# A change to a kernel

A Trainium2 kernel in raw Bass. Each change is traced through the code before it is run; then its result is given, and at the end why.

## The inputs

The reference program's inputs, by name, type and shape:

~~~text
x: float32 [3125, 64]
src: int32 [100000]
dst: int32 [100000]
edge_attr_32: float32 [100000, 32]
edge_attr_64: float32 [100000, 64]
edge_attr_9: float32 [100000, 9]
edge_weight: float32 [100000]
L0_gnn_Wq: float32 [64, 128]
L0_gnn_Cqk: float32 [64, 9, 128]
L0_gnn_Cv: float32 [64, 9, 128]
L0_gnn_k_w1: float32 [64, 64]
L0_gnn_k_b1: float32 [64]
L0_gnn_k_w2: float32 [64, 128]
L0_gnn_k_b2: float32 [128]
L0_gnn_v_w1: float32 [64, 64]
L0_gnn_v_b1: float32 [64]
L0_gnn_v_w2: float32 [64, 128]
L0_gnn_v_b2: float32 [128]
L0_gnn_W_out: float32 [128, 64]
L0_gnn_W_self: float32 [64, 64]
L0_gnn_gamma: float32 [64]
L0_gnn_beta: float32 [64]
L1_gnn_W_w: float32 [64, 64]
L1_gnn_W_b: float32 [64]
L1_gnn_attn_w: float32 [128, 4]
L1_gnn_attn_b: float32 [4]
L1_gnn_decay_rate: float32 [1]
L1_gnn_proj_w: float32 [256, 64]
L1_gnn_proj_b: float32 [64]
L1_gnn_ln_g: float32 [64]
L1_gnn_ln_b: float32 [64]
L2_gnn_W1: float32 [3, 64, 64]
L2_gnn_W2: float32 [3, 64, 64]
L2_gnn_gamma: float32 [3, 64]
L2_gnn_beta: float32 [3, 64]
L2_gnn_eps: float32 [3]
L3_gnn_W_msg1: float32 [160, 128]
L3_gnn_b_msg1: float32 [128]
L3_gnn_g_msg: float32 [128]
L3_gnn_be_msg: float32 [128]
L3_gnn_W_msg2: float32 [128, 128]
L3_gnn_b_msg2: float32 [128]
L3_gnn_W_upd1: float32 [192, 128]
L3_gnn_b_upd1: float32 [128]
L3_gnn_g_upd: float32 [128]
L3_gnn_be_upd: float32 [128]
L3_gnn_W_upd2: float32 [128, 64]
L3_gnn_b_upd2: float32 [64]
~~~

## The kernel

This version passes the check below. Parts that the changes do not touch are left out, as marked.

~~~python
from contextlib import ExitStack
import numpy as np
import concourse.bass as bass
from concourse import mybir
F32 = mybir.dt.float32
I32 = mybir.dt.int32
ALU = mybir.AluOpType
ACT = mybir.ActivationFunctionType
AX_X = mybir.AxisListType.X
P = 128
N, D, E = 3125, 64, 100000
NB = 25
NP = P * NB
PV = N // NB
SC = 512
CH = SC // P
T = 2 * -(-E // (2 * SC))
# ... lines 18 to 22 left out
HEADS1 = 4
# ... lines 24 to 26 left out
W1 = HEADS1 * D + HEADS1
# ... lines 28 to 34 left out
    def at(self, n):
        return n + self.base
    def passed(self, n):
        self.base += n
def known_ge(t, k):
    return t >= k if isinstance(t, int) else True
def known_lt(t, k):
    return t < k if isinstance(t, int) else True
def run_steps(eng, body, steps, before=0, after=0, first=4):
# ... lines 44 to 50 left out
def build(nc, a, out):
    with ExitStack() as top:
# ... lines 53 to 66 left out
        bank = [top.enter_context(nc.psum_tensor(f"bank{i}", [P, 512], F32)) for i in range(8)]
        names = {}
        def S(name):
            if name not in names:
                names[name] = Sem(nc, top, name)
            return names[name]
        ident = sb(top, "ident", [P, P])
# ... lines 74 to 125 left out
        def turn(jobs):
# ... lines 127 to 132 left out
            with nc.Block() as block:
                @block.tensor
                def _(pe):
                    for k, (src, dst, w, back, g, n) in enumerate(work):
                        if k >= 2:
                            pe.wait_ge(emptied.h, emptied.at(k - 1))
                        for j in range(n):
                            if back:
                                mm = nc.tensor.transpose(bank[k % 2][:, j * w:(j + 1) * w],
                                                         src[:, (g + j) * P:(g + j + 1) * P], ident[0:w, 0:w])
                            else:
                                mm = nc.tensor.transpose(bank[k % 2][0:w, j * P:(j + 1) * P],
# ... lines 145 to 157 left out
        def product_T(terms, m, dst, func=ACT.Copy):
            made, emptied = S("turned"), S("emptied")
            cuts = [(c, min(512, NP - c)) for c in range(0, NP, 512)]
            with nc.Block() as block:
                @block.tensor
                def _(pe):
                    for k, (c, n) in enumerate(cuts):
                        if k >= 2:
                            pe.wait_ge(emptied.h, emptied.at(k - 1))
                        for j, (lhsT, rhs) in enumerate(terms):
                            mm = nc.tensor.matmul(bank[k % 2][0:m, 0:n], lhsT, rhs[:, c:c + n],
# ... lines 169 to 177 left out
        def product_rows(terms, w, dst, bias=None):
# ... lines 179 to 181 left out
            with nc.Block() as block:
                @block.tensor
                def _(pe):
                    for k, (g, n) in enumerate(cuts):
                        if k >= 2:
                            pe.wait_ge(emptied.h, emptied.at(k - 1))
                        for b in range(n):
                            for j, (tform, weights) in enumerate(terms):
                                mm = nc.tensor.matmul(bank[k % 2][:, b * w:(b + 1) * w],
# ... lines 191 to 264 left out
        def prepare():
            ZW = EP * D // P // 16
            with ExitStack() as ctx:
# ... lines 268 to 278 left out
                before = sb(ctx, "before", [P, 2, NB])
# ... lines 280 to 293 left out
                with nc.Block() as block:
# ... lines 295 to 365 left out
                    def _(sp):
# ... lines 367 to 375 left out
                        sp.dma_start(rows1[EP:EP + 1, :], zero[0:1, 0:W1]).then_inc(sent.h, 16)
# ... lines 377 to 388 left out
        def gather_step(pool, t, par, i, what, steps, idx_in, slots_free, gathered):
            if not (known_ge(t, 0) and known_lt(t, steps)):
# ... lines 391 to 395 left out
            nc.gpsimd.sem_inc(S("pool_turn").h, 1)
            for dst, table, index in what(par):
                nc.gpsimd.indirect_dma_start(out=dst, out_offset=None, in_=table,
                                             in_offset=bass.IndirectOffsetOnAxis(ap=index, axis=0)
                                             ).then_inc(gathered[par].h, 16)
        def edges(d, t):
            return d[bass.ds(t * SC, SC)]
        def layer0_edges():
            with ExitStack() as ctx:
# ... lines 405 to 412 left out
                gx = sb(ctx, "gx", [P, 2, CH, 2 * D])
# ... lines 414 to 426 left out
                pd = sb(ctx, "pd", [P, 2, 2 * SC])
                pv = sb(ctx, "pv", [P, SC])
                num = sb(ctx, "num", [P, 2, SC])
                den = sb(ctx, "den", [P, 2, SC])
# ... lines 431 to 441 left out
                idx_in, ef_in, sh_in, rst_in = ([S(f"{n}{j}") for j in range(2)] for n in ("idx_in", "feat_in", "sh_in", "rst_in"))
                gathered, stored = ([S(f"{n}{j}") for j in range(2)] for n in ("gathered", "stored"))
                xT, qT, h_ps, hid_ok, wk_ps, wk_ok, wv_ps, wv_ok = (S(n) for n in (
                    "xT", "qT", "h_ps", "hid_ok", "wk_ps", "wk_ok", "wv_ps", "wv_ok"))
                z_ok, k_ps, v_ps, kw_ok, qk_ok, s_ps, mx_ok, arg_ok = (S(n) for n in (
                    "z_ok", "k_ps", "v_ps", "kw_ok", "qk_ok", "s_ps", "mx_ok", "arg_ok"))
                pd_ok, val_ok, pv_ok, scanned, o_ps, o_ok, tmp_ok, sub_ok = (S(n) for n in (
                    "pd_ok", "val_ok", "pv_ok", "scanned", "o_ps", "o_ok", "tmp_ok", "sub_ok"))
                def gathers(par):
                    for j in range(CH):
                        yield gx[:, par, j, :], tab_dup, idx[:, par, j:j + 1]
                    for j in range(CH):
                        yield gq[:, par, j, :], tab_q, idx[:, par, CH + j:CH + j + 1]
                with nc.Block() as block:
                    @block.sync
                    def _(sp):
                        def body(t, par, i):
                            if known_lt(t, T):
                                if known_ge(t, 2):
                                    sp.wait_ge(gathered[par].h, gathered[par].at(i * (16 * 2 * CH)))
# ... lines 462 to 469 left out
                                if known_ge(t, 2):
                                    sp.wait_ge(arg_ok.h, arg_ok.at(t - 1))
                                sp.dma_start(rst[:, par, :], edges(reset_add, t).partition_broadcast(P)).then_inc(rst_in[par].h, 16)
                            if known_ge(t, 3):
                                u = t - 3
                                sp.wait_ge(o_ok.h, o_ok.at(u + 1))
# ... lines 476 to 481 left out
                    def _(pool):
                        run_steps(pool, lambda t, par, i: gather_step(pool, t, par, i, gathers, T, idx_in, (xT, qT), gathered), T)
                    @block.tensor
                    def _(pe):
                        def heads_in(t, par, i):
# ... lines 487 to 490 left out
                            pe.wait_ge(gathered[par].h, gathered[par].at((i + 1) * (16 * 2 * CH)))
                            if known_ge(t, 1):
                                pe.wait_ge(z_ok.h, z_ok.at(t))
                            for c in range(CH):
                                mm = nc.tensor.transpose(bX[:, c * P:(c + 1) * P], gx[:, par, c, :], ident[:])
                            mm.then_inc(xT.h, 1)
                        def queries_in(t, par, i):
                            if known_ge(t, 1):
                                pe.wait_ge(qk_ok.h, qk_ok.at(t))
                            for c in range(CH):
                                mm = nc.tensor.transpose(bQ[:, c * P:(c + 1) * P], gq[:, par, c, :], ident[:])
                            mm.then_inc(qT.h, 1)
                        def contract(bankx, coef, par, pairs_of):
                            for j in pairs_of:
                                n = P if j < ZPAIRS - 1 else D
                                mm = nc.tensor.matmul(bankx[:], coef[0:n, j, :], z[0:n, par, j, :],
                                                      start=(j == 0), stop=(j == ZPAIRS - 1))
                            return mm
                        def body(t, par, i):
                            nxt = (t + 1, 1 - par, i + par)
                            mid = known_ge(t, 0) and known_lt(t, T)
                            if mid:
                                pe.wait_ge(hid_ok.h, hid_ok.at(t + 1))
                                if isinstance(t, int) and t == 1:
                                    pe.wait_ge(wv_ok.h, wv_ok.at(1))
                                if known_ge(t, 2):
                                    pe.wait_ge(o_ok.h, o_ok.at(t - 1))
                                nc.tensor.matmul(bW[:], w2[0:D, :], hid[0:D, par, :], start=True, stop=True).then_inc(wk_ps.h, 1)
                            if known_lt(t, T - 1):
                                heads_in(*nxt)
                            if mid:
                                pe.wait_ge(wk_ok.h, wk_ok.at(t + 1))
                                nc.tensor.matmul(bW[:], w2[D:P, :], hid[D:P, par, :], start=True, stop=True).then_inc(wv_ps.h, 1)
# ... lines 524 to 526 left out
                                contract(bK, ck, par, range(ZPAIRS)).then_inc(k_ps.h, 1)
                            if known_ge(t, 1):
                                pe.wait_ge(scanned.h, scanned.at(2 * t))
                                if known_ge(t, 2):
                                    pe.wait_ge(o_ok.h, o_ok.at(t - 1))
                                if mid:
                                    pe.wait_ge(wv_ok.h, wv_ok.at(t + 1))
                                for c in range(CH):
                                    nc.tensor.transpose(bO[:, c * P:(c + 1) * P], num[:, 1 - par, c * P:(c + 1) * P], ident[:])
                                for c in range(CH):
                                    mm = nc.tensor.transpose(bW[:, c * P:(c + 1) * P], den[:, 1 - par, c * P:(c + 1) * P], ident[:])
                                mm.then_inc(o_ps.h, 1)
                            if mid:
# ... lines 540 to 542 left out
                                pe.wait_ge(qk_ok.h, qk_ok.at(t + 1))
                                if known_ge(t, 1):
                                    pe.wait_ge(arg_ok.h, arg_ok.at(t))
                                nc.tensor.matmul(bS[:], headsum[:], qk[:], start=True, stop=True).then_inc(s_ps.h, 1)
                                contract(bV, cv, par, range(2, ZPAIRS)).then_inc(v_ps.h, 1)
                            if known_lt(t, T - 1):
# ... lines 549 to 551 left out
                    def _(act):
                        def body(t, par, i):
                            mid = known_ge(t, 0) and known_lt(t, T)
                            if mid:
                                act.wait_ge(wk_ps.h, wk_ps.at(t + 1))
# ... lines 557 to 559 left out
                            if known_lt(t, T - 1):
                                act.wait_ge(h_ps.h, h_ps.at(t + 2))
                                if known_ge(t, 1):
                                    act.wait_ge(wv_ps.h, wv_ps.at(t))
                                nc.scalar.activation(hid[:, 1 - par, :], bH[:], ACT.Relu, bias=b1[:]).then_inc(hid_ok.h, 1)
                            if mid:
                                act.wait_ge(wv_ps.h, wv_ps.at(t + 1))
# ... lines 567 to 569 left out
                            if known_ge(t, 1):
                                act.wait_ge(o_ps.h, o_ps.at(t))
                                if known_ge(t, 3):
                                    act.wait_ge(stored[1 - par].h, stored[1 - par].at((i - 1 + par) * 16))
                                nc.scalar.activation(o[:, 1 - par, :, 0:P], bO[:].rearrange("p (c w) -> p c w", w=P), ACT.Copy)
                                nc.scalar.activation(o[:, 1 - par, :, P:W0], bW[:].rearrange("p (c h r) -> p c h r", c=CH, h=HEADS0)[:, :, :, 0],
                                                     ACT.Copy).then_inc(o_ok.h, 1)
                            if mid:
                                act.wait_ge(arg_ok.h, arg_ok.at(t + 1))
                                if known_ge(t, 2):
                                    act.wait_ge(scanned.h, scanned.at(2 * (t - 1)))
                                nc.scalar.activation(pd[:, par, :], arg[:, par, :], ACT.Exp).then_inc(pd_ok.h, 1)
                        run_steps(act, body, T, before=1, after=1)
                    @block.vector
                    def _(dve):
                        nc.vector.memset(mx[:, 1, :], -BIG).then_inc(tmp_ok.h, 1)
                        nc.vector.memset(num[:, 1, :], 0.0).then_inc(tmp_ok.h, 1)
                        nc.vector.memset(den[:, 1, :], 0.0).then_inc(tmp_ok.h, 1)
                        dve.wait_ge(tmp_ok.h, tmp_ok.at(3))
                        tmp_ok.passed(3)
                        def body(t, par, i):
                            old = 1 - par
                            mid = known_ge(t, 0) and known_lt(t, T)
                            if known_lt(t, T - 1):
                                dve.wait_ge(xT.h, xT.at(t + 2))
                                dve.wait_ge(sh_in[old].h, sh_in[old].at((i + par + 1) * 32))
                                if known_ge(t, 1):
                                    dve.wait_ge(v_ps.h, v_ps.at(t))
# ... lines 598 to 601 left out
                            if known_ge(t, 1):
                                dve.wait_ge(pd_ok.h, pd_ok.at(t))
                                dve.wait_ge(val_ok.h, val_ok.at(t))
                                nc.vector.tensor_tensor(pv[:], pd[:, old, 0:SC], val[:, old, :], ALU.mult).then_inc(pv_ok.h, 1)
                                if known_ge(t, 3):
                                    dve.wait_ge(o_ps.h, o_ps.at(t - 2))
                                nc.vector.tensor_tensor_scan(den[:, old, :], pd[:, old, SC:2 * SC], pd[:, old, 0:SC],
                                                             den[:, par, SC - 1:SC], ALU.mult, ALU.add).then_inc(scanned.h, 1)
                                dve.wait_ge(pv_ok.h, pv_ok.at(t))
                                nc.vector.tensor_tensor_scan(num[:, old, :], pd[:, old, SC:2 * SC], pv[:],
                                                             num[:, par, SC - 1:SC], ALU.mult, ALU.add).then_inc(scanned.h, 1)
                            if mid:
                                dve.wait_ge(k_ps.h, k_ps.at(t + 1))
# ... lines 615 to 620 left out
                                nc.vector.tensor_tensor(qk[:], kw[:], bQ[:], ALU.mult).then_inc(qk_ok.h, 1)
# ... lines 622 to 624 left out
                                nc.vector.tensor_tensor_scan(mx[:, par, 1:SC + 1], rst[:, par, :], bS[:],
                                                             mx[:, old, SC:SC + 1], ALU.add, ALU.max).then_inc(mx_ok.h, 1)
                                dve.wait_ge(mx_ok.h, mx_ok.at(t + 1))
                                nc.vector.tensor_tensor(arg[:, par, SC:2 * SC], mx[:, par, 0:SC], rst[:, par, :], ALU.add).then_inc(sub_ok.h, 1)
                                nc.vector.tensor_tensor(arg[:, par, 0:SC], bS[:], mx[:, par, 1:SC + 1], ALU.subtract)
                                dve.wait_ge(sub_ok.h, sub_ok.at(t + 1))
                                nc.vector.tensor_tensor(arg[:, par, SC:2 * SC], arg[:, par, SC:2 * SC], mx[:, par, 1:SC + 1],
                                                        ALU.subtract).then_inc(arg_ok.h, 1)
                                dve.wait_ge(v_ps.h, v_ps.at(t + 1))
                                dve.wait_ge(wv_ok.h, wv_ok.at(t + 1))
                                nc.vector.tensor_tensor(val[:, par, :], wv[:], bV[:], ALU.mult).then_inc(val_ok.h, 1)
                        run_steps(dve, body, T, before=1, after=1)
                for j in range(2):
                    for s, n in ((idx_in, 16), (ef_in, 16), (sh_in, 32), (rst_in, 16), (gathered, 32 * CH), (stored, 16)):
                        s[j].passed(n * T2)
                for s in (xT, qT, h_ps, hid_ok, wk_ps, wk_ok, wv_ps, wv_ok, z_ok, k_ps, v_ps, kw_ok, qk_ok, s_ps,
                          mx_ok, arg_ok, pd_ok, val_ok, pv_ok, o_ps, o_ok, sub_ok):
                    s.passed(T)
                scanned.passed(2 * T)
        def layer1_edges():
            with ExitStack() as ctx:
                aw = sb(ctx, "aw", [P, HEADS1])
                lw = sb(ctx, "lw", [P, P])
                ab = sb(ctx, "ab", [P, 1])
                pick = sb(ctx, "pick1", [P, HEADS1])
                spread = sb(ctx, "spread1", [P, 2, P])
                idx = sb(ctx, "idx1", [P, 2, 2 * CH], I32)
                gx = sb(ctx, "gx1", [P, 2, CH, 2 * D])
                pair = sb(ctx, "pair1", [P, 2, SC])
                xs = sb(ctx, "xs1", [P, 2, SC])
                rst = sb(ctx, "rst1", [P, 2, SC])
                dec = sb(ctx, "dec1", [P, 2, SC])
                lr = sb(ctx, "lr1", [P, SC])
                sc = sb(ctx, "sc1", [P, SC])
                mx = sb(ctx, "mx1", [P, 2, SC + 1])
                run = sb(ctx, "run1", [P, SC])
                gap = sb(ctx, "gap1", [P, 2, SC])
                arg = sb(ctx, "arg1", [P, 2 * SC])
                pd = sb(ctx, "pd1", [P, 2, 2 * SC])
                pv = sb(ctx, "pv1", [P, 2, SC])
                num = sb(ctx, "num1", [P, 2, 2, SC])
                den = sb(ctx, "den1", [P, 2, SC])
                o = sb(ctx, "o1", [P, 2, CH, W1])
                load_all([(aw[0:D, :], a["attn_w"][D:2 * D, :]), (aw[D:P, :], a["attn_w"][0:D, :]), (pick[:], a["pick1"]),
                          (spread[:], a["spread1"].rearrange("r (g m) -> r g m", g=2))]
                         + [(ab[32 * h:32 * (h + 1), :], a["attn_b"][h:h + 1].partition_broadcast(32)) for h in range(HEADS1)])
                bA, bL, bP0, bD0, bP1, bD1, bO0, bO1 = bank
                idx_in, rst_in, dec_in, gathered, stored = ([S(f"{n}{j}") for j in range(2)] for n in (
# ... lines 673 to 680 stand in the diff
                    for j in range(CH):
                        yield gx[:, par, j, 0:D], tab_row, idx[:, par, CH + j:CH + j + 1]
                with nc.Block() as block:
                    @block.sync
                    def _(sp):
                        def body(t, par, i):
                            if known_lt(t, T):
                                if known_ge(t, 2):
                                    sp.wait_ge(gathered[par].h, gathered[par].at(i * (32 * CH)))
                                sp.dma_start(idx[:, par, :], a["idx"][bass.ds(t, 1)].rearrange("t p j -> p (t j)")).then_inc(idx_in[par].h, 16)
                                if known_ge(t, 2):
                                    sp.wait_ge(lr_ok.h, lr_ok.at(t - 1))
                                sp.dma_start(dec[:, par, :], edges(decay_row, t).partition_broadcast(P)).then_inc(dec_in[par].h, 16)
                                if known_ge(t, 2):
                                    sp.wait_ge(sub_ok.h, sub_ok.at(t - 1))
                                sp.dma_start(rst[:, par, :], edges(reset_add, t).partition_broadcast(P)).then_inc(rst_in[par].h, 16)
                            if known_ge(t, 4):
                                u = t - 4
                                sp.wait_ge(o_ok.h, o_ok.at(u + 1))
                                sp.dma_start(rows1[bass.ds(u * SC, SC), :].rearrange("(c p) w -> p c w", p=P),
                                             o[:, par, :, :]).then_inc(stored[par].h, 16)
                        run_steps(sp, body, T, after=4)
                        for j in range(2):
                            sp.wait_ge(stored[j].h, stored[j].at(16 * T2))
                    @block.gpsimd
                    def _(pool):
                        run_steps(pool, lambda t, par, i: gather_step(pool, t, par, i, gathers, T, idx_in, (aT,), gathered), T)
# ... lines 708 to 757 stand in the diff
                                if known_ge(t, 2):
                                    act.wait_ge(pv_ok.h, pv_ok.at(t - 1))
                                nc.scalar.activation(xs[0:D, par, :], pair[D:P, par, :], ACT.Copy)
                                nc.scalar.activation(xs[D:P, par, :], pair[D:P, par, :], ACT.Copy).then_inc(xs_ok.h, 1)
                            if known_lt(t, T - 1):
                                act.wait_ge(aT.h, aT.at(t + 2))
# ... lines 764 to 778 stand in the diff
                                    act.wait_ge(pd_ok.h, pd_ok.at(t))
                                nc.scalar.activation(arg[:, 0:SC], gap[:, par, :], ACT.Relu, scale=-1.0).then_inc(arg_ok.h, 1)
# ... lines 781 to 789 stand in the diff
                        for h in range(HEADS1):
                            ins = nc.vector.tensor_copy(lw[:, 32 * h:32 * (h + 1)], aw[:, h:h + 1].to_broadcast([P, 32]))
                        ins.then_inc(tmp_ok.h, 1)
                        nc.vector.memset(mx[:, 1], -BIG).then_inc(tmp_ok.h, 1)
                        nc.vector.memset(num[:, 1], 0.0).then_inc(tmp_ok.h, 1)
                        nc.vector.memset(den[:, 1], 0.0).then_inc(tmp_ok.h, 1)
# ... lines 796 to 807 stand in the diff
                                nc.vector.scalar_tensor_tensor(out=lr[:], in0=bL[:], scalar=ab[:], in1=dec[:, par, :],
                                                               op0=ALU.add, op1=ALU.mult).then_inc(lr_ok.h, 1)
                                nc.vector.tensor_copy(mx[:, par, 0:1], mx[:, old, SC:SC + 1])
                                dve.wait_ge(lr_ok.h, lr_ok.at(t + 1))
                                nc.vector.scalar_tensor_tensor(out=sc[:], in0=lr[:], scalar=0.2, in1=lr[:],
                                                               op0=ALU.mult, op1=ALU.max).then_inc(sc_ok.h, 1)
                                dve.wait_ge(rst_in[par].h, rst_in[par].at((i + 1) * 16))
                                dve.wait_ge(sc_ok.h, sc_ok.at(t + 1))
                                nc.vector.tensor_tensor_scan(mx[:, par, 1:SC + 1], rst[:, par, :], sc[:],
                                                             mx[:, old, SC:SC + 1], ALU.add, ALU.max).then_inc(mx_ok.h, 1)
# ... lines 818 to 831 stand in the diff
                        run_steps(dve, body, T, after=1)
                tmp_ok.passed(4)
# ... lines 834 to 840 stand in the diff
        def layer2_edges(layer):
            with ExitStack() as ctx:
                idx = sb(ctx, f"idx2_{layer}", [P, 2, 2 * CH], I32)
                gx = sb(ctx, f"gx2_{layer}", [P, 2, CH, 2 * D])
                keep = sb(ctx, f"keep2_{layer}", [P, 2, SC])
                sums = sb(ctx, f"sums2_{layer}", [P, 2, SC])
                o = sb(ctx, f"o2_{layer}", [P, 2, CH, 2 * D])
                idx_in, keep_in, gathered, stored = ([S(f"{n}{j}") for j in range(2)] for n in (
                    "idx_in", "rst_in", "gathered", "stored"))
                xT, scanned, o_ps, o_ok, tmp_ok = (S(n) for n in ("xT", "scanned", "o_ps", "o_ok", "tmp_ok"))
                def gathers(par):
                    for j in range(CH):
                        for half in range(2):
                            yield gx[:, par, j, half * D:(half + 1) * D], tab_row, idx[:, par, half * CH + j:half * CH + j + 1]
                with nc.Block() as block:
                    @block.sync
                    def _(sp):
                        def body(t, par, i):
                            if known_lt(t, T2):
                                if known_ge(t, 2):
                                    sp.wait_ge(gathered[par].h, gathered[par].at(i * (32 * CH)))
                                sp.dma_start(idx[:, par, :], a["idx_halves"][bass.ds(t, 1)].rearrange("t p j -> p (t j)")).then_inc(idx_in[par].h, 16)
                                if known_ge(t, 2):
                                    sp.wait_ge(scanned.h, scanned.at(t - 1))
                                sp.dma_start(keep[0:D, par, :], edges(keep_mul, t).partition_broadcast(D)).then_inc(keep_in[par].h, 16)
                                sp.dma_start(keep[D:P, par, :], edges(keep_mul, t + T2).partition_broadcast(D)).then_inc(keep_in[par].h, 16)
                            if known_ge(t, 3):
                                u = t - 3
                                sp.wait_ge(o_ok.h, o_ok.at(u + 1))
                                sp.dma_start(rows2[bass.ds(u * SC, SC), :].rearrange("(c p) w -> p c w", p=P),
                                             o[:, 1 - par, :, :]).then_inc(stored[1 - par].h, 16)
                        run_steps(sp, body, T2, after=3)
                        for j in range(2):
                            sp.wait_ge(stored[j].h, stored[j].at(8 * T2))
                    @block.gpsimd
                    def _(pool):
                        run_steps(pool, lambda t, par, i: gather_step(pool, t, par, i, gathers, T2, idx_in, (xT,), gathered), T2)
                    @block.tensor
                    def _(pe):
                        def body(t, par, i):
                            if known_lt(t, T2):
                                pe.wait_ge(gathered[par].h, gathered[par].at((i + 1) * (32 * CH)))
                                if known_ge(t, 2):
                                    pe.wait_ge(scanned.h, scanned.at(t - 1))
                                for c in range(CH):
                                    mm = nc.tensor.transpose(bank[par][:, c * P:(c + 1) * P], gx[:, par, c, :], ident[:])
                                mm.then_inc(xT.h, 1)
                            if known_ge(t, 1):
                                pe.wait_ge(scanned.h, scanned.at(t))
                                if known_ge(t, 3):
                                    pe.wait_ge(o_ok.h, o_ok.at(t - 2))
                                for c in range(CH):
                                    mm = nc.tensor.transpose(bank[3 - par][:, c * P:(c + 1) * P], sums[:, 1 - par, c * P:(c + 1) * P], ident[:])
                                mm.then_inc(o_ps.h, 1)
                        run_steps(pe, body, T2, after=1)
                    @block.vector
                    def _(dve):
                        nc.vector.memset(sums[:, 1, :], 0.0).then_inc(tmp_ok.h, 1)
                        dve.wait_ge(tmp_ok.h, tmp_ok.at(1))
                        def body(t, par, i):
                            dve.wait_ge(xT.h, xT.at(t + 1))
                            dve.wait_ge(keep_in[par].h, keep_in[par].at((i + 1) * 32))
                            if known_ge(t, 2):
                                dve.wait_ge(o_ps.h, o_ps.at(t - 1))
                            if known_ge(t, 1):
                                dve.wait_ge(scanned.h, scanned.at(t))
                            nc.vector.tensor_tensor_scan(sums[:, par, :], keep[:, par, :], bank[par][:],
                                                         sums[:, 1 - par, SC - 1:SC], ALU.mult, ALU.add).then_inc(scanned.h, 1)
                        run_steps(dve, body, T2)
                    @block.scalar
                    def _(act):
                        def body(t, par, i):
                            act.wait_ge(o_ps.h, o_ps.at(t + 1))
                            if known_ge(t, 2):
                                act.wait_ge(stored[par].h, stored[par].at(i * 16))
                            nc.scalar.activation(o[:, par, :, :], bank[2 + par][:].rearrange("p (c w) -> p c w", w=P),
                                                 ACT.Copy).then_inc(o_ok.h, 1)
                        run_steps(act, body, T2)
                tmp_ok.passed(1)
                for j in range(2):
                    for s, n in ((idx_in, 16), (keep_in, 32), (gathered, 32 * CH), (stored, 16)):
                        s[j].passed(n * T2 // 2)
                for s in (xT, scanned, o_ps, o_ok):
                    s.passed(T2)
        def layer3_edges():
            EF = 32
            with ExitStack() as ctx:
# ... lines 928 to 933 left out
                gx = sb(ctx, "gx3", [P, 2, CH, 2 * D])
# ... lines 935 to 937 left out
                pair = sb(ctx, "pair3", [P, 2, SC])
# ... lines 939 to 948 left out
                with nc.Block() as block:
                    @block.vector
                    def _(dve):
# ... lines 952 to 958 left out
                        chain(dve, nc.vector.memset(pair[D:P, 1, :], 0.0))
                bA, bH, bT, bO = (bank[2 * k:2 * k + 2] for k in range(4))
                idx_in, ea_in, hold_in, keep_in, dst_in, gathered, stored = ([S(f"{n}{j}") for j in range(2)] for n in (
                    "idx_in", "feat_in", "hold_in", "rst_in", "sh_in", "gathered", "stored"))
                aT, src_ok, dst_ok, h_ps, sq_ok, ssum_ok, var_ok, rstd_ok, nrm_ok = (S(n) for n in (
                    "xT", "hid_ok", "z_ok", "h_ps", "wk_ok", "v_ps", "wv_ok", "pd_ok", "kw_ok"))
                t_ps, si_ok, scanned, o_ps, o_ok = (S(n) for n in ("k_ps", "pv_ok", "scanned", "o_ps", "o_ok"))
                def gathers(par):
                    for j in range(CH):
                        yield gx[:, par, j, 0:D], tab_row, idx[:, par, j:j + 1]
                with nc.Block() as block:
                    @block.sync
                    def _(sp):
                        def body(t, par, i):
                            old = 1 - par
                            if known_lt(t, T - 1):
                                if known_ge(t, 1):
                                    sp.wait_ge(gathered[old].h, gathered[old].at((i + par) * (16 * CH)))
                                sp.dma_start(idx[:, old, :], a["idx"][bass.ds(t + 1, 1)].rearrange("t p j -> p (t j)")).then_inc(idx_in[old].h, 16)
                                if known_ge(t, 1):
                                    sp.wait_ge(aT.h, aT.at(t))
                                    nc.sync.sem_inc(S("sp_turn").h, 1)
                                sp.dma_start(gx[:, old, :, D:2 * D], dst_first[bass.ds(t * SC + SC, SC), :].rearrange("(c p) w -> p c w", p=P)
                                             ).then_inc(dst_in[old].h, 16)
                                if known_ge(t, 1):
                                    sp.wait_ge(dst_ok.h, dst_ok.at(t))
                                    nc.sync.sem_inc(S("sp_turn").h, 1)
                                sp.dma_start(hold[D:P, old, :], edges(keep_mul, t + 1).partition_broadcast(D)).then_inc(hold_in[old].h, 16)
                            if known_ge(t, 0) and known_lt(t, T):
                                if known_ge(t, 2):
                                    sp.wait_ge(h_ps.h, h_ps.at(t - 1))
                                    nc.sync.sem_inc(S("sp_turn").h, 1)
                                sp.dma_start(ea[0:EF, par, :], a["ea"][:, bass.ds(t * SC, SC)]).then_inc(ea_in[par].h, 16)
                            if known_ge(t, 3):
                                u = t - 3
                                if known_ge(t, 5):
                                    sp.wait_ge(scanned.h, scanned.at(t - 4))
                                sp.dma_start(keep[:, old, :], edges(keep_mul, u).partition_broadcast(P)).then_inc(keep_in[old].h, 16)
                            if known_ge(t, 5):
                                u = t - 5
                                sp.wait_ge(o_ok.h, o_ok.at(u + 1))
# ... lines 1000 to 1002 left out
                        for u in (T - 2, T - 1):
                            sp.wait_ge(o_ok.h, o_ok.at(u + 1))
# ... lines 1005 to 1009 left out
                    def _(pool):
                        def body(t, par, i):
                            old = 1 - par
                            gather_step(pool, t, par, i, gathers, T, idx_in, (aT,), gathered)
# ... lines 1014 to 1020 left out
                    def _(pe):
                        def body(t, par, i):
                            old = 1 - par
                            if known_lt(t, T - 1):
                                pe.wait_ge(gathered[old].h, gathered[old].at((i + par + 1) * (16 * CH)))
# ... lines 1026 to 1029 left out
                                for c in range(CH):
                                    mm = nc.tensor.transpose(bA[old][:, c * P:(c + 1) * P], gx[:, old, c, :], ident[:])
                                mm.then_inc(aT.h, 1)
                            if known_ge(t, 2) and known_lt(t, T + 2):
# ... lines 1034 to 1036 left out
                                for c in range(CH):
                                    mm = nc.tensor.transpose(bT[par][:, c * P:(c + 1) * P], nrm[:, par, c * P:(c + 1) * P], ident[:])
                                mm.then_inc(t_ps.h, 1)
                            if known_ge(t, 0) and known_lt(t, T):
# ... lines 1041 to 1045 left out
                                for c in range(CH):
                                    cut_c = slice(c * P, (c + 1) * P)
                                    nc.tensor.matmul(bH[par][:, cut_c], pair[:, par, cut_c], wab[:], start=True, stop=False)
                                    mm = nc.tensor.matmul(bH[par][:, cut_c], ea[:, par, cut_c], wc[:], start=False, stop=True)
                                mm.then_inc(h_ps.h, 1)
                            if known_ge(t, 3):
                                pe.wait_ge(scanned.h, scanned.at(t - 2))
                                if known_ge(t, 5):
                                    pe.wait_ge(o_ok.h, o_ok.at(t - 4))
                                for c in range(CH):
                                    mm = nc.tensor.transpose(bO[old][:, c * P:(c + 1) * P], sums[:, old, c * P:(c + 1) * P], ident[:])
                                mm.then_inc(o_ps.h, 1)
                        run_steps(pe, body, T, before=1, after=3, first=6)
                    @block.scalar
                    def _(act):
                        def body(t, par, i):
                            old = 1 - par
                            if known_ge(t, 1) and known_lt(t, T + 1):
# ... lines 1064 to 1067 left out
                            if known_ge(t, 4):
                                act.wait_ge(o_ps.h, o_ps.at(t - 3))
                                if known_ge(t, 6):
                                    act.wait_ge(stored[par].h, stored[par].at((i - 2) * 16))
                                nc.scalar.activation(o[:, par, :, :], bO[par][:].rearrange("p (c w) -> p c w", w=P), ACT.Copy).then_inc(o_ok.h, 1)
                            if known_lt(t, T - 1):
                                act.wait_ge(aT.h, aT.at(t + 2))
                                if known_ge(t, 1):
                                    act.wait_ge(h_ps.h, h_ps.at(t))
                                nc.scalar.activation(pair[0:D, old, :], bA[old][0:D, :], ACT.Copy).then_inc(src_ok.h, 1)
                            if known_ge(t, 2) and known_lt(t, T + 2):
                                act.wait_ge(t_ps.h, t_ps.at(t - 1))
                                if known_ge(t, 4):
                                    act.wait_ge(scanned.h, scanned.at(t - 3))
# ... lines 1082 to 1084 left out
                    def _(dve):
                        def body(t, par, i):
                            old = 1 - par
                            if known_ge(t, 2) and known_lt(t, T + 2):
# ... lines 1089 to 1094 left out
                            if known_ge(t, 1) and known_lt(t, T + 1):
# ... lines 1096 to 1101 left out
                            if known_lt(t, T - 1):
                                dve.wait_ge(aT.h, aT.at(t + 2))
# ... lines 1104 to 1108 left out
                                nc.vector.tensor_tensor_scan(pair[D:P, old, :], hold[D:P, old, :], bA[old][D:P, :],
                                                             pair[D:P, par, SC - 1:SC], ALU.mult, ALU.add).then_inc(dst_ok.h, 1)
                            if known_ge(t, 3):
                                dve.wait_ge(si_ok.h, si_ok.at(t - 2))
                                dve.wait_ge(keep_in[old].h, keep_in[old].at((i + par - 1) * 16))
                                if known_ge(t, 5):
                                    dve.wait_ge(o_ps.h, o_ps.at(t - 4))
                                if known_ge(t, 4):
                                    dve.wait_ge(scanned.h, scanned.at(t - 3))
                                nc.vector.tensor_tensor_scan(sums[:, old, :], keep[:, old, :], si[:, old, :],
                                                             sums[:, par, SC - 1:SC], ALU.mult, ALU.add).then_inc(scanned.h, 1)
                        run_steps(dve, body, T, before=1, after=3, first=6)
                for j in range(2):
                    for s, n in ((idx_in, 16), (ea_in, 16), (hold_in, 16), (keep_in, 16), (dst_in, 16), (gathered, 16 * CH), (stored, 16)):
                        s[j].passed(n * T2)
                for s in (aT, src_ok, dst_ok, h_ps, sq_ok, ssum_ok, var_ok, rstd_ok, nrm_ok, t_ps, si_ok, scanned, o_ps, o_ok):
# ... lines 1125 to 1309 left out
    before = np.concatenate([np.full(1, -1, dst.dtype), dst[:-1]])
# ... lines 1311 to 1350 left out
~~~

## The check

Each version is built for the chip and then run in the instruction-level simulator with its race detector on. The run must end, and the outputs must be finite and agree with the reference within bounds. A version can fail by a data race, a semaphore race, a deadlock, NaN or inf, wrong values, a read of memory that it has not written, or a refusal by the build. The simulator fills memory that was never written with NaN and refuses most reads of bytes that still belong to an earlier tile.

## Change 1, to the kernel above

~~~diff
--- before.py
+++ after.py
@@ -673,8 +673,8 @@
                     "idx_in", "rst_in", "feat_in", "gathered", "stored"))
                 aT, pair_ok, xs_ok, l_ps, lr_ok, sc_ok, mx_ok, sub_ok, arg_ok, gap_ok = (S(n) for n in (
                     "xT", "hid_ok", "wk_ok", "s_ps", "wv_ok", "kw_ok", "mx_ok", "sub_ok", "arg_ok", "val_ok"))
-                pd_ok, f_ps, pv_ok, den_ok, scanned, o_ps, o_ok, tmp_ok = (S(n) for n in (
-                    "pd_ok", "k_ps", "pv_ok", "qk_ok", "scanned", "o_ps", "o_ok", "tmp_ok"))
+                pd_ok, p_ps, d_ps, pv_ok, den_ok, scanned, den_ps, dn_ok, o_ps, o_ok, tmp_ok = (S(n) for n in (
+                    "pd_ok", "k_ps", "v_ps", "pv_ok", "qk_ok", "scanned", "wk_ps", "wv_ps", "o_ps", "o_ok", "tmp_ok"))
                 def gathers(par):
                     for j in range(CH):
                         yield gx[:, par, j, D:2 * D], tab_row, idx[:, par, j:j + 1]
@@ -708,50 +708,54 @@
                     @block.tensor
                     def _(pe):
                         pe.wait_ge(tmp_ok.h, tmp_ok.at(1))
-                        def turn_in(t, par, i):
-                            pe.wait_ge(gathered[par].h, gathered[par].at((i + 1) * (32 * CH)))
-                            if known_ge(t, 1):
-                                pe.wait_ge(pair_ok.h, pair_ok.at(t))
-                            for c in range(CH):
-                                mm = nc.tensor.transpose(bA[:, c * P:(c + 1) * P], gx[:, par, c, :], ident[:])
-                            mm.then_inc(aT.h, 1)
                         def body(t, par, i):
                             old = 1 - par
-                            if known_ge(t, 0) and known_lt(t, T):
-                                pe.wait_ge(pair_ok.h, pair_ok.at(t + 1))
-                                if isinstance(t, int) and t in (1, 2):
-                                    pe.wait_ge(lr_ok.h, lr_ok.at(t))
-                                if known_ge(t, 3):
-                                    pe.wait_ge(o_ok.h, o_ok.at(t - 2))
-                                nc.tensor.matmul(bL[:], lw[:], pair[:, par, :], start=True, stop=True).then_inc(l_ps.h, 1)
-                            if known_ge(t, 1) and known_lt(t, T + 1):
-                                pe.wait_ge(pd_ok.h, pd_ok.at(t))
-                                if known_ge(t, 2):
-                                    pe.wait_ge(scanned.h, scanned.at(2 * (t - 1)))
-                                for g, bp, bd in ((0, bP0, bD0), (1, bP1, bD1)):
-                                    nc.tensor.matmul(bp[:], spread[:, g, :], pd[:, old, 0:SC], start=True, stop=True)
-                                    mm = nc.tensor.matmul(bd[:], spread[:, g, :], pd[:, old, SC:2 * SC], start=True, stop=True)
-                                mm.then_inc(f_ps.h, 1)
                             if known_lt(t, T - 1):
-                                turn_in(t + 1, old, i + par)
+                                pe.wait_ge(gathered[old].h, gathered[old].at((i + par + 1) * (32 * CH)))
+                                if known_ge(t, 0):
+                                    pe.wait_ge(pair_ok.h, pair_ok.at(t + 1))
+                                for c in range(CH):
+                                    mm = nc.tensor.transpose(bA[:, c * P:(c + 1) * P], gx[:, old, c, :], ident[:])
+                                mm.then_inc(aT.h, 1)
                             if known_ge(t, 2):
-                                pe.wait_ge(scanned.h, scanned.at(2 * (t - 1)))
                                 pe.wait_ge(den_ok.h, den_ok.at(t - 1))
                                 if known_lt(t, T):
                                     pe.wait_ge(lr_ok.h, lr_ok.at(t + 1))
+                                for c in range(CH):
+                                    mm = nc.tensor.matmul(bL[:, c * HEADS1:(c + 1) * HEADS1], den[:, par, c * P:(c + 1) * P], pick[:],
+                                                          start=True, stop=True)
+                                mm.then_inc(den_ps.h, 1)
+                                pe.wait_ge(scanned.h, scanned.at(2 * (t - 1)))
                                 if known_ge(t, 3):
                                     pe.wait_ge(o_ok.h, o_ok.at(t - 2))
-                                for c in range(CH):
-                                    nc.tensor.matmul(bL[:, c * HEADS1:(c + 1) * HEADS1], den[:, par, c * P:(c + 1) * P], pick[:],
-                                                     start=True, stop=True)
                                 for g, b in ((0, bO0), (1, bO1)):
                                     for c in range(CH):
                                         mm = nc.tensor.transpose(b[:, c * P:(c + 1) * P], num[:, par, g, c * P:(c + 1) * P], ident[:])
                                 mm.then_inc(o_ps.h, 1)
+                            if known_lt(t, T - 1):
+                                pe.wait_ge(pair_ok.h, pair_ok.at(t + 2))
+                                if known_ge(t, 0):
+                                    pe.wait_ge(lr_ok.h, lr_ok.at(t + 1))
+                                if known_ge(t, 2):
+                                    pe.wait_ge(dn_ok.h, dn_ok.at(t - 1))
+                                nc.tensor.matmul(bL[:], lw[:], pair[:, old, :], start=True, stop=True).then_inc(l_ps.h, 1)
+                            if known_ge(t, 0) and known_lt(t, T):
+                                pe.wait_ge(pd_ok.h, pd_ok.at(t + 1))
+                                if known_ge(t, 1):
+                                    pe.wait_ge(pv_ok.h, pv_ok.at(t))
+                                for g, bp in ((0, bP0), (1, bP1)):
+                                    mm = nc.tensor.matmul(bp[:], spread[:, g, :], pd[:, par, 0:SC], start=True, stop=True)
+                                mm.then_inc(p_ps.h, 1)
+                                for g, bd in ((0, bD0), (1, bD1)):
+                                    if known_ge(t, 1):
+                                        pe.wait_ge(scanned.h, scanned.at(2 * t - 1 + g))
+                                    mm = nc.tensor.matmul(bd[:], spread[:, g, :], pd[:, par, SC:2 * SC], start=True, stop=True)
+                                mm.then_inc(d_ps.h, 1)
                         run_steps(pe, body, T, before=1, after=2)
                     @block.scalar
                     def _(act):
                         def body(t, par, i):
+                            old = 1 - par
                             mid = known_ge(t, 0) and known_lt(t, T)
                             if mid:
                                 act.wait_ge(pair_ok.h, pair_ok.at(t + 1))
@@ -764,15 +768,13 @@
                                 if known_ge(t, 1):
                                     act.wait_ge(l_ps.h, l_ps.at(t))
                                     act.wait_ge(xs_ok.h, xs_ok.at(t))
-                                nc.scalar.activation(pair[:, 1 - par, :], bA[:], ACT.Copy).then_inc(pair_ok.h, 1)
+                                nc.scalar.activation(pair[:, old, :], bA[:], ACT.Copy).then_inc(pair_ok.h, 1)
                             if known_ge(t, 2):
-                                act.wait_ge(o_ps.h, o_ps.at(t - 1))
+                                act.wait_ge(den_ps.h, den_ps.at(t - 1))
                                 if known_ge(t, 4):
                                     act.wait_ge(stored[par].h, stored[par].at((i - 1) * 16))
-                                nc.scalar.activation(o[:, par, :, 2 * P:W1], bL[:, 0:CH * HEADS1].rearrange("p (c w) -> p c w", w=HEADS1), ACT.Copy)
-                                for g, b in ((0, bO0), (1, bO1)):
-                                    ins = nc.scalar.activation(o[:, par, :, g * P:(g + 1) * P], b[:].rearrange("p (c w) -> p c w", w=P), ACT.Copy)
-                                ins.then_inc(o_ok.h, 1)
+                                nc.scalar.activation(o[:, par, :, 2 * P:W1], bL[:, 0:CH * HEADS1].rearrange("p (c w) -> p c w", w=HEADS1),
+                                                     ACT.Copy).then_inc(dn_ok.h, 1)
                             if mid:
                                 act.wait_ge(gap_ok.h, gap_ok.at(t + 1))
                                 if known_ge(t, 1):
@@ -781,9 +783,14 @@
                                 nc.scalar.activation(arg[:, SC:2 * SC], gap[:, par, :], ACT.Relu).then_inc(arg_ok.h, 1)
                                 act.wait_ge(arg_ok.h, arg_ok.at(2 * t + 2))
                                 if known_ge(t, 2):
-                                    act.wait_ge(f_ps.h, f_ps.at(t - 1))
+                                    act.wait_ge(d_ps.h, d_ps.at(t - 1))
                                     act.wait_ge(den_ok.h, den_ok.at(t - 1))
                                 nc.scalar.activation(pd[:, par, :], arg[:], ACT.Exp, scale=-1.0).then_inc(pd_ok.h, 1)
+                            if known_ge(t, 2):
+                                act.wait_ge(o_ps.h, o_ps.at(t - 1))
+                                for g, b in ((0, bO0), (1, bO1)):
+                                    ins = nc.scalar.activation(o[:, par, :, g * P:(g + 1) * P], b[:].rearrange("p (c w) -> p c w", w=P), ACT.Copy)
+                                ins.then_inc(o_ok.h, 1)
                         run_steps(act, body, T, before=1, after=2)
                     @block.vector
                     def _(dve):
@@ -796,12 +803,6 @@
                         dve.wait_ge(tmp_ok.h, tmp_ok.at(4))
                         def body(t, par, i):
                             old = 1 - par
-                            if known_ge(t, 1):
-                                dve.wait_ge(pd_ok.h, pd_ok.at(t))
-                                if known_ge(t, 3):
-                                    dve.wait_ge(o_ps.h, o_ps.at(t - 2))
-                                nc.vector.tensor_tensor_scan(den[:, old, :], pd[:, old, SC:2 * SC], pd[:, old, 0:SC],
-                                                             den[:, par, SC - 1:SC], ALU.mult, ALU.add).then_inc(den_ok.h, 1)
                             if known_ge(t, 0) and known_lt(t, T):
                                 dve.wait_ge(l_ps.h, l_ps.at(t + 1))
                                 dve.wait_ge(dec_in[par].h, dec_in[par].at((i + 1) * 16))
@@ -818,14 +819,24 @@
                                 dve.wait_ge(mx_ok.h, mx_ok.at(t + 1))
                                 nc.vector.tensor_tensor(run[:], mx[:, par, 0:SC], rst[:, par, :], ALU.add).then_inc(sub_ok.h, 1)
                                 dve.wait_ge(sub_ok.h, sub_ok.at(t + 1))
+                                if known_ge(t, 2):
+                                    dve.wait_ge(arg_ok.h, arg_ok.at(2 * (t - 1)))
                                 nc.vector.tensor_tensor(gap[:, par, :], sc[:], run[:], ALU.subtract).then_inc(gap_ok.h, 1)
                             if known_ge(t, 1):
-                                dve.wait_ge(f_ps.h, f_ps.at(t))
+                                dve.wait_ge(pd_ok.h, pd_ok.at(t))
+                                if known_ge(t, 3):
+                                    dve.wait_ge(o_ps.h, o_ps.at(t - 2))
+                                nc.vector.tensor_tensor_scan(den[:, old, :], pd[:, old, SC:2 * SC], pd[:, old, 0:SC],
+                                                             den[:, par, SC - 1:SC], ALU.mult, ALU.add).then_inc(den_ok.h, 1)
+                                dve.wait_ge(p_ps.h, p_ps.at(t))
                                 dve.wait_ge(xs_ok.h, xs_ok.at(t))
+                                if known_ge(t, 2):
+                                    dve.wait_ge(scanned.h, scanned.at(2 * (t - 1)))
                                 for g, bp in ((0, bP0), (1, bP1)):
                                     ins = nc.vector.tensor_tensor(pv[:, g, :], bp[:], xs[:, old, :], ALU.mult)
                                 ins.then_inc(pv_ok.h, 1)
                                 dve.wait_ge(pv_ok.h, pv_ok.at(t))
+                                dve.wait_ge(d_ps.h, d_ps.at(t))
                                 for g, bd in ((0, bD0), (1, bD1)):
                                     nc.vector.tensor_tensor_scan(num[:, old, g, :], bd[:], pv[:, g, :],
                                                                  num[:, par, g, SC - 1:SC], ALU.mult, ALU.add).then_inc(scanned.h, 1)
@@ -834,7 +845,7 @@
                 for j in range(2):
                     for s, n in ((idx_in, 16), (dec_in, 16), (rst_in, 16), (gathered, 32 * CH), (stored, 16)):
                         s[j].passed(n * T2)
-                for s in (aT, pair_ok, xs_ok, l_ps, lr_ok, sc_ok, mx_ok, sub_ok, gap_ok, pd_ok, f_ps, pv_ok, den_ok, o_ps, o_ok):
+                for s in (aT, pair_ok, xs_ok, l_ps, lr_ok, sc_ok, mx_ok, sub_ok, gap_ok, pd_ok, p_ps, d_ps, pv_ok, den_ok, den_ps, dn_ok, o_ps, o_ok):
                     s.passed(T)
                 scanned.passed(2 * T)
                 arg_ok.passed(2 * T)
~~~

### Trace

1. The diff, in order.
   - Semaphores: `f_ps` becomes `p_ps` ("k_ps") and `d_ps` ("v_ps"). `den_ps` ("wk_ps") and `dn_ok` ("wv_ps") are new.
   - PE: the body is reordered to bA turn, den matmul into bL, num turns into bO0/bO1, logits into bL one step ahead, then bP and bD.
   - ACT, part 1: `old` is added. The single o block splits into a bL copy (`dn_ok`) before the gap work and bO copies (`o_ok`) after the exp.
   - ACT, part 2: the pd guard is now `d_ps` instead of `f_ps`.
   - DVE: the den scan moves after gap. `arg_ok`, `scanned` and `d_ps` waits are added.
   - Tail: the `passed` list is extended.

2. Sizes. E = 100000 and SC = 512 give T = 2*98 = 196. `run_steps(..., before=1, after=2)` runs t = -1 to 197 on PE and ACT. DVE has after=1, so it runs to 196. The body of `run_steps` is left out, but the guards and final counts agree with this range: den_ps increments for t = 2..197, which is 196 = T.

3. Names. Does any new semaphore clash inside the layer? The names in the layer's two `S(n)` tuples are xT, hid_ok, wk_ok, s_ps, wv_ok, kw_ok, mx_ok, sub_ok, arg_ok, val_ok, pd_ok, k_ps, v_ps, pv_ok, qk_ok, scanned, wk_ps, wv_ps, o_ps, o_ok, tmp_ok. All are distinct. Layer 0 ends with `s.passed(T)` for wk_ps, wv_ps, k_ps and v_ps, and the new list advances p_ps, d_ps, den_ps and dn_ok by T. Each has T increments here: p_ps and d_ps at t = 0..195, den_ps and dn_ok at t = 2..197. The bases stay right.

4. First trips.
   - t = -1: PE turns step 0 into bA (aT=1). ACT copies pair (pair_ok=1). PE issues the logits of step 0 (l_ps=1).
   - t = 0: PE turns step 1 after pair_ok 1, then needs pair_ok 2 and lr_ok 1. DVE supplies lr_ok from l_ps 1. Then `pd_ok.at(1)` comes from ACT's exp after gap_ok 1, and PE fills bP and bD.
   - t = 1: DVE needs l_ps 2, done in PE body 0. Its den scan needs pd_ok 1, and its pv needs p_ps 1. PE D needs pd_ok 2, pv_ok 1, scanned 1 and 2. Every source is in an earlier body or earlier in the same one.

5. Middle trip, t = 10, for a cycle.
   - PE: den_ok 9 (DVE body 9), lr_ok 11 (DVE body 10, fed by l_ps 11 from PE body 9), scanned 18 (DVE body 9), o_ok 8 (ACT body 9). Logits need pair_ok 12, lr_ok 11 and dn_ok 9 (ACT body 10, fed by den_ps 9 just issued).
   - PE D needs pd_ok 11, from ACT body 10 after gap_ok 11. DVE issues gap before anything needing the new bP.
   - ACT's last block needs o_ps 9, already issued by PE in body 10.
   - SP's store of u = 6 needs o_ok 7 from ACT body 8, and ACT body 10 waits for that slot. No cycle appears.

6. pd and arg reuse. ACT body t overwrites pd[par] of step t-2. Readers are the bP and bD matmuls and the den scan. `d_ps.at(t - 1)` covers bD and, since the Trainium skill's TensorE page says matmuls complete in program order, the earlier bP ones. `den_ok.at(t - 1)` covers the scan. gap[par] is guarded by the new `arg_ok.at(2 * (t - 1))`: step t-2 completes at exactly that count.

7. bP, bD, pv and num. bP is rewritten for step t after `pv_ok.at(t)`, the last read of step t-1. bD g is rewritten after scanned 2t-1+g: for t = 10, g = 0 needs 19, the tenth step's first scan, and g = 1 needs 20. These are the right scans. pv is overwritten after scanned 2(t-1), which also orders num's carry column. The removed `f_ps` route to that carry is thus replaced. Num's slot reuse has `o_ps.at(t - 2)` ahead of it in the DVE body.

8. den carry. The scan for step t-1 reads den[:, par, SC-1:SC] of step t-2. Is that write complete? DVE body t-1 later waits `pv_ok.at(t - 1)` on a later DVE instruction, and the Vector queue is strict FIFO, so that scan has finished. For den slot reuse, o_ps t-2 follows the den matmul on PE. Closed.

9. xs and bA. xs[par] is overwritten after pv_ok t-1, and pv reads after xs_ok t. bA is rewritten for t+1 after pair_ok t+1. Both counts match their last readers.

10. bL in the middle. It has two writers, logits and den, and two readers, DVE's lr and ACT's den copy. The den matmul of body t waits `lr_ok.at(t + 1)`, so lr of step t has read. The logits of body t wait `dn_ok.at(t - 1)`, so ACT's copy of step t-2 has read. This alternation relies on the logits block for the dn_ok wait.

11. bL at the tail, where `if known_lt(t, T - 1)` drops the logits block and its dn_ok wait.
    - Body 195: PE writes step 193's den into bL (den_ps 194). The dn_ok 194 wait is absent, but D runs and waits `pd_ok.at(196)`. ACT issues that exp after the bL copy in body 195 and is strict FIFO, so body 196's den matmul is ordered behind the copy.
    - Body 196: PE waits den_ok 195, writes step 194's den into bL (den_ps 195), waits scanned 390 and o_ok 194, turns num and increments o_ps 195. C and D are both skipped.
    - Body 197: PE waits `den_ok.at(196)`; the lr_ok wait is skipped because t is not below T. It then writes step 195's den into bL. `o_ok.at(195)` is waited only after that matmul.

12. Does den_ok 196 imply ACT's body 196 read of bL? That read is `nc.scalar.activation(o[:, par, :, 2 * P:W1], bL[:, 0:CH * HEADS1]...)` after den_ps 195 and `stored[par]`. den_ok 196 comes from DVE body 196, whose waits are pd_ok 196 (ACT body 195) and o_ps 194 (PE body 196 not needed). Nothing there reaches ACT body 196. PE's own last ACT-derived wait is o_ok 194, the end of ACT body 195. So the bL write of body 197 and the bL read of body 196 are unordered, on the same 16 columns of the same bank. In the removed code, o_ok t-2 was waited before the den matmul; that covered this case, since o_ok followed the bL read.

13. Could the two meet in time? ACT body 196 may be held by the store of step 192, while den_ok 196 needs the exp of body 195, o_ps 194 and a scan. No semaphore chain closes it. The Trainium skill's PSUM page warns that a TensorE write and a ScalarE access to one bank and quadrant at once raise a collision.

14. Operand rules. The moved instructions keep their engines, shapes and bank widths. All the new places in PSUM are written by PE before their reads. No space change occurs.

15. Weighing. The steady state and start hold, and no deadlock was found. The one fault is at the drain: body 197's den matmul overwrites bL with no order after ACT's body 196 copy. Wrong values would be only a consequence on some schedules. The forecast is that the race detector reports a PSUM data race on bL in layer 1's last steps.

Verdict before the run: it fails with a data race (chance of passing: 6 in 100).

### Result

The version failed with a data race.

~~~text
PsumBankConflict: PSUM bank conflict (core 0): Activation READ(bank1) and the earlier PE WRITE(bank1) both use PSUM bank 1, partitions 0-31, and nothing orders them: the earlier instruction is PE instruction #10152 and engine Activation is only synchronized with PE instructions through #10140.
Prior Instruction I-3344 :  PE Matmult out=[dt.float32@bank1_set+12:[[512, 128], [1, 4]]] in=[dt.float32@pick1_set:[[4, 128], [1, 4]], dt.float32@den1_set+896:[[1024, 128], [1, 128]]] start_tensor_calc=True stop_tensor_calc=True tile_size=(128, 128) tile_position=(0, 0)  update:S[wk_ps]++1
Current Instruction I-3545 : ACT Activation wait:S[stored0]>=3120 out=[dt.float32@o1_set+256:[[2080, 128], [260, 4], [1, 4]]] in=[dt.float32@bank1_set:[[512, 128], [1, 16]], 0, 1, 0] func=ActivationFunctionType.Copy  update:S[wv_ps]++1
~~~

## Trying a fix

Steps 11 and 12 found it. `den1_set+896` is `par` 1, `c` 3, so PE #10152 ends body 197's den matmuls. `o1_set+256` and `stored0` 3120 = 1568 + 97*16 belong to ACT body 196's copy; #10140 is body 196's last den matmul, twelve instructions earlier.

~~~diff
--- before.py
+++ after.py
@@ -720,4 +720,6 @@
                             if known_ge(t, 2):
                                 pe.wait_ge(den_ok.h, den_ok.at(t - 1))
+                                if known_ge(t, 3):
+                                    pe.wait_ge(dn_ok.h, dn_ok.at(t - 2))
                                 if known_lt(t, T):
                                     pe.wait_ge(lr_ok.h, lr_ok.at(t + 1))
~~~

Body 197 now waits for `dn_ok` 195, which ACT body 196 raises once its `bL` read is complete, so the overwrite follows the read. That copy needs only `den_ps` 195 and an earlier store, so no cycle forms. The next `dn_ok` increment needs the den matmul behind this wait, so no uncounted one races. Earlier bodies already waited for this count at the logits. The remaining risk is a fault hidden in the last steps or a later layer. Chance of passing: 93 in 100.

The patched version passed the check.

The run confirms the cure, though not on a chip. The order added is the one needed: body 197's den matmul no longer overlaps ACT's copy. "Earlier bodies already waited for this count at the logits" fails for body 196, whose 194 `pd_ok` implied. "Needs only" omits ACT's body 195 work queued ahead of the copy. The 1568 rests on the left-out T2, likely 98.

## Why change 1 failed

The deciding rule, from the Trainium skill's PSUM page, is that two engines on one bank and quadrant must be ordered. Before the change `o_ok.at(t - 2)` stood ahead of the den matmuls and followed the bL copy. The logits block's `dn_ok` wait replaced it, but stops at the drain. A chip is exposed too: step 194's denominators can be overwritten before the copy, or the accesses collide (not run).

The trace in hindsight. The forecast was right. Steps 11 and 12 decided it: they followed bL past the last logits block to the pair in the message. Their counts hold when recounted. Step 13 left open whether the two could meet. The message takes PE's write as the earlier one and finds no order, and the copy carries the wait for the store of step 192 that the step named; it does not show what held the copy back. Step 2 leaned on the left-out body of `run_steps`, and the message agrees with its range. The trace named no second fault, and the patched version showed none.

To carry over. When a wait moves into a pipeline block that a bound such as `known_lt(t, T - 1)` switches off, run the drain trips by hand. For each PSUM bank still written there, check that the last read by another engine is ordered before the write, by a wait of its own or through another wait.
